# A change to a kernel

A Trainium2 kernel in Tile for eight cores. Each change is traced through the code before it is run; then its result is given, and at the end why.

## The inputs

From the reference program:

~~~python
kernel_name = 'mk_decoder_preln_d1_seqx_r8_529eca'
~~~

The reference program's inputs, by name, type and shape, before any split over the cores:

~~~text
x: bfloat16 [4, 256, 128]
ctx_1024: bfloat16 [4, 1601, 128]
L0_attn_w_attn: bfloat16 [384, 128]
L0_attn_b_attn: bfloat16 [384]
L0_attn_w_proj: bfloat16 [128, 128]
L0_attn_b_proj: bfloat16 [128]
L0_xattn_Wq: bfloat16 [128, 128]
L0_xattn_bq: bfloat16 [128]
L0_xattn_Wk: bfloat16 [128, 128]
L0_xattn_bk: bfloat16 [128]
L0_xattn_Wv: bfloat16 [128, 128]
L0_xattn_bv: bfloat16 [128]
L0_xattn_Wo: bfloat16 [128, 128]
L0_xattn_bo: bfloat16 [128]
L0_ffn_router_w: bfloat16 [128, 8]
L0_ffn_router_b: bfloat16 [8]
L0_ffn_routed_w1: bfloat16 [8, 128, 64]
L0_ffn_routed_w3: bfloat16 [8, 128, 64]
L0_ffn_routed_w2: bfloat16 [8, 64, 128]
L0_ffn_shared_w1: bfloat16 [2, 128, 64]
L0_ffn_shared_w3: bfloat16 [2, 128, 64]
L0_ffn_shared_w2: bfloat16 [2, 64, 128]
~~~

## The kernel

This version passes the check below.

~~~python
import numpy as np
import ml_dtypes
import concourse.bass as bass
from concourse import mybir
BF = mybir.dt.bfloat16
F32 = mybir.dt.float32
ALU = mybir.AluOpType
ACTF = mybir.ActivationFunctionType
AX = mybir.AxisListType
D = 128
H = 16
HD = 8
NCTX = 1601
NKT = 13
EPS = 1e-5
MASKED = -1.0e30
FAR = -3.3e38
TAKEN = -3.0e38
PADV = -2.0e38
KEEP = 50
ISQ = 1.0 / float(np.sqrt(8.0))
N0, N1, N2, NC_ = 24, 40, 64, 104
NROWS = (N0, N1, N2)
def input_shard_spec():
    return {
        "x": (("core_a", "core_b"), None, None),
        "ctx_1024": (("core_a", "core_b"), None, None),
    }
def _const_tables():
    a = np.zeros((8, 128, 256 + 4 * NC_), np.float32)
    b = np.zeros((8, 128, 256 + 128 + 256 + 256), np.float32)
    t = np.arange(128)[:, None]
    j = np.arange(128)[None, :]
    for pid in range(8):
        par = pid % 2
        r = np.arange(64)
        tok = 2 * r + par
        strict = ((j < t) & (j > 0)).astype(np.float32)
        sel = (t == tok[None, :]).astype(np.float32)
        lneg = -(t < tok[None, :]).astype(np.float32)
        z40, z64 = np.zeros((128, 40)), np.zeros((128, 64))
        sel_b = np.concatenate([sel, z40], 1)
        l_b = np.concatenate([lneg, z40], 1)
        l_a = np.concatenate([z64 - 1, lneg[:, 24:]], 1)
        sel_a = np.concatenate([z64, sel[:, 24:]], 1)
        a[pid] = np.concatenate([np.eye(128), strict, sel_b, l_b, l_a, sel_a], 1)
        first = np.ones((128, 128)) * (j > 0)
        smask1 = np.concatenate([first, (j < t).astype(np.float32)], 1)
        cz = (j > tok[:, None])
        eye = (j == tok[:, None])
        def rows(m):
            o = np.zeros((128, m.shape[1]), np.float32)
            o[: m.shape[0]] = m
            return o
        pen0 = rows(cz[:24] * MASKED)
        pen = rows(np.concatenate([
            np.concatenate([np.zeros((64, 128)), cz * FAR], 1),
            np.concatenate([cz[24:] * FAR, np.full((40, 128), FAR)], 1)], 0))
        ney = rows(np.concatenate([
            np.concatenate([np.ones((64, 128)), 1 - eye], 1),
            np.concatenate([1 - eye[24:], np.ones((40, 128))], 1)], 0) * MASKED)
        b[pid] = np.concatenate([smask1, pen0, pen, ney], 1)
    return a.astype(ml_dtypes.bfloat16), b.astype(ml_dtypes.bfloat16)
def kernel(tc, ins, outs):
    nc = tc.nc
    V, S, G, T, SP = nc.vector, nc.scalar, nc.gpsimd, nc.tensor, nc.sync
    out = outs[0]
    ta, tb = _const_tables()
    dca = nc.inline_tensor(ta, name="cst_a")
    dcb = nc.inline_tensor(tb, name="cst_b")
    from contextlib import ExitStack
    es = ExitStack()
    cp = es.enter_context(tc.sbuf_pool(name="cp", bufs=1))
    wk = es.enter_context(tc.sbuf_pool(name="wk", bufs=2))
    pb = es.enter_context(tc.sbuf_pool(name="pb", bufs=4))
    psc = es.enter_context(tc.psum_pool(name="psc", bufs=2))
    pso = es.enter_context(tc.psum_pool(name="pso", bufs=1))
    psx = es.enter_context(tc.psum_pool(name="psx", bufs=1))
    pss = es.enter_context(tc.psum_pool(name="pss", bufs=2))
    pools = {"c": (psc, 2), "o": (pso, 1), "x": (psx, 1), "s": (pss, 1)}
    def bc(ap, shape):
        return ap.to_broadcast(shape)
    def ps(tag, dt=F32):
        pool, banks = pools[tag]
        return pool.tile([128, banks * (512 if dt == F32 else 1024)], dt, name=f"ps_{tag}", tag=f"ps_{tag}")
    hmask = cp.tile([128, H], F32, name="hmask")
    G.memset(hmask[:], ISQ)
    G.affine_select(out=hmask[:], in_=hmask[:], pattern=[[-HD, H]], compare_op=ALU.is_ge, fill=0.0, base=0, channel_multiplier=1)
    G.affine_select(out=hmask[:], in_=hmask[:], pattern=[[HD, H]], compare_op=ALU.is_ge, fill=0.0, base=HD - 1, channel_multiplier=-1)
    hm = {}
    for r in (4, 2):
        t = cp.tile([128, H // r, r], F32, name=f"hmx{r}")
        G.tensor_copy(t[:], hmask[:].rearrange("p (a r) -> p a r", r=r))
        o = cp.tile([128, r], F32, name=f"hm{r}")
        hm[r] = (t, o)
    mhalf = cp.tile([128, 2], F32, name="mhalf")
    G.memset(mhalf[:], -0.5)
    epsc = cp.tile([128, 1], F32, name="epsc")
    V.memset(epsc[:], EPS)
    junk = cp.tile([128, 512], BF, name="junk")
    V.memset(junk[:], 0.0)
    brow = cp.tile([128, 7, D], BF, name="brow")
    V.memset(brow[:], 0.0)
    rrow = cp.tile([128, 8], BF, name="rrow")
    V.memset(rrow[:], 0.0)
    ones = cp.tile([128, 128], BF, name="ones")
    V.memset(ones[:], 1.0)
    S.preload_act_table_set("natural_log_exp_and_others")
    x_sb = cp.tile([128, 2, D], BF, name="x_sb")
    SP.dma_start(out=x_sb[:], in_=ins["x"][0].rearrange("(t p) d -> p t d", p=128))
    wa = cp.tile([128, 3, D], BF, name="wa")
    S.dma_start(out=wa[:], in_=ins["L0_attn_w_attn"].rearrange("(c p) i -> p c i", p=128))
    pid = SP.partition_id()
    ca = cp.tile([128, 256 + 4 * NC_], BF, name="ca")
    SP.dma_start(out=ca[:], in_=dca[bass.ds(pid, 1), :, :].rearrange("o p f -> (o p) f"))
    ident, smask0 = ca[:, 0:128], ca[:, 128:256]
    selb, lb, la, sela = (ca[:, 256 + i * NC_:256 + (i + 1) * NC_] for i in range(4))
    sel = selb[:, 0:64]
    S.dma_start(out=brow[0:1, 0:3, :], in_=ins["L0_attn_b_attn"].rearrange("(o c d) -> o c d", o=1, c=3))
    ctxm = cp.tile([128, 12, D], BF, name="ctxm")
    SP.dma_start(out=ctxm[:], in_=ins["ctx_1024"][0, 0:1536, :].rearrange("(p k) d -> p k d", k=12))
    ctxr = cp.tile([65, D], BF, name="ctxr")
    S.dma_start(out=ctxr[:], in_=ins["ctx_1024"][0, 1536:1601, :])
    wx = cp.tile([128, 5, D], BF, name="wx")
    SP.dma_start(out=wx[:, 0, :], in_=ins["L0_xattn_Wk"][:, :])
    SP.dma_start(out=wx[:, 1, :], in_=ins["L0_xattn_Wv"][:, :])
    cb = cp.tile([128, 896], BF, name="cb")
    SP.dma_start(out=cb[:], in_=dcb[bass.ds(pid, 1), :, :].rearrange("o p f -> (o p) f"))
    smask1, pen0, pen, ney = cb[:, 0:256], cb[:, 256:384], cb[:, 384:640], cb[:, 640:896]
    SP.dma_start(out=wx[:, 2, :], in_=ins["L0_attn_w_proj"][:, :])
    SP.dma_start(out=wx[:, 3, :], in_=ins["L0_xattn_Wq"][:, :])
    SP.dma_start(out=wx[:, 4, :], in_=ins["L0_xattn_Wo"][:, :])
    for k, nm in ((3, "L0_xattn_bq"), (4, "L0_xattn_bk"), (5, "L0_xattn_bv"), (6, "L0_xattn_bo")):
        G.dma_start(out=brow[0:1, k, :], in_=ins[nm].rearrange("(o d) -> o d", o=1))
    prow = cp.tile([128, D], BF, name="prow")
    G.memset(prow[:], 0.0)
    G.dma_start(out=prow[0:1, :], in_=ins["L0_attn_b_proj"].rearrange("(o d) -> o d", o=1))
    G.dma_start(out=rrow[0:1, :], in_=ins["L0_ffn_router_b"].rearrange("(o d) -> o d", o=1))
    va = cp.tile([128, 2, H, 9], BF, name="va")
    G.memset(va[:, :, :, 8:9], 1.0)
    vc = cp.tile([128, NKT, 8, 17], BF, name="vc")
    G.memset(vc[:, :, :, 16:17], 1.0)
    work = cp.tile([128, 264], F32, name="work")
    G.memset(work[:, 256:264], PADV)
    mkc = cp.tile([128, 256], BF, name="mkc")
    G.memset(mkc[:], 0.0)
    rw = cp.tile([128, 8], BF, name="rw")
    G.dma_start(out=rw[:], in_=ins["L0_ffn_router_w"][:, :])
    w1 = cp.tile([128, 10, 64], BF, name="w1")
    w3 = cp.tile([128, 10, 64], BF, name="w3")
    w2 = cp.tile([128, 5, D], BF, name="w2")
    SP.dma_start(out=w1[:, 0:8, :], in_=ins["L0_ffn_routed_w1"].rearrange("e d h -> d e h"))
    SP.dma_start(out=w1[:, 8:10, :], in_=ins["L0_ffn_shared_w1"].rearrange("e d h -> d e h"))
    SP.dma_start(out=w3[:, 0:8, :], in_=ins["L0_ffn_routed_w3"].rearrange("e d h -> d e h"))
    SP.dma_start(out=w3[:, 8:10, :], in_=ins["L0_ffn_shared_w3"].rearrange("e d h -> d e h"))
    SP.dma_start(out=w2[:, 0:4, :], in_=ins["L0_ffn_routed_w2"].rearrange("e h d -> (e h) d").rearrange("(a q) d -> q a d", q=128))
    SP.dma_start(out=w2[:, 4, :], in_=ins["L0_ffn_shared_w2"].rearrange("e h d -> (e h) d"))
    identf = cp.tile([128, 128], F32, name="identf")
    def ln_stats(srcs, n, pool=False):
        k = len(srcs)
        st = wk.tile([128, k, 6], F32, name="ln_st", tag="ln_st")
        mv = wk.tile([128, k, 2], F32, name="ln_mv", tag="ln_mv")
        for t, s in enumerate(srcs):
            V.bn_stats(st[:n, t, :], s)
            V.bn_aggr(mv[:n, t, :], st[:n, t, :])
        rs = wk.tile([128, k], F32, name="ln_rs", tag="ln_rs")
        if pool:
            G.tensor_scalar(rs[:n], mv[:n, :, 1], EPS, None, ALU.add)
            G.tensor_tensor(rs[:n], rs[:n], mhalf[:n, 0:k], ALU.pow)
        else:
            S.activation(rs[:n], mv[:n, :, 1], ACTF.Ln, bias=epsc[:n], scale=1.0)
            S.activation(rs[:n], rs[:n], ACTF.Exp, scale=-0.5)
        return mv, rs
    def layernorm(src, n, name, pool=False):
        mv, rs = ln_stats([src], n, pool)
        xn = wk.tile([128, D], BF, name=name, tag="xn")
        V.tensor_scalar(xn[:n], src, mv[:n, 0, 0:1], rs[:n, 0:1], ALU.subtract, ALU.mult)
        return xn
    def self_pv(po, ptile, n, kt, first, last):
        for h in range(H):
            mm = T.matmul(po[:n, h * 9:(h + 1) * 9], lhsT=ptile[:, h, 0:n], rhs=va[:, kt, h, :],
                          start=(first and h == 0), stop=last, skip_group_check=True)
        return mm
    E = mybir.EngineType
    with tc.manual_schedule(engines={E.PE, E.DVE, E.Activation}):
        pj = ps("c")
        for _ in range(8):
            T.matmul(pj[:, 0:512], lhsT=junk[:, 0:128], rhs=junk[:], start=True, stop=True)
        mv, rs = ln_stats([x_sb[:, 0, :], x_sb[:, 1, :]], 128)
        xn1 = cp.tile([128, 2, D], BF, name="xn1")
        for t in range(2):
            V.tensor_scalar(xn1[:, t, :], x_sb[:, t, :], mv[:, t, 0:1], rs[:, t:t + 1], ALU.subtract, ALU.mult)
        pt = ps("c", BF)
        for c in range(3):
            T.transpose(pt[:, c * 128:(c + 1) * 128], wa[:, c, :], ident)
        waT = cp.tile([128, 3, D], BF, name="waT")
        S.copy(waT[:].rearrange("p a b -> p (a b)"), pt[:, 0:384])
        bcf = cp.tile([128, 6], F32, name="bcf")
        pbc = ps("s")
        for c in range(3):
            T.matmul(pbc[:, c:c + 1], lhsT=brow[:, c, :], rhs=ones[:, 0:1], start=True, stop=True)
        S.copy(bcf[:, 0:3], pbc[:, 0:3])
        pt = ps("x", BF)
        for t in range(2):
            T.transpose(pt[:, t * 128:(t + 1) * 128], xn1[:, t, :], ident)
        xnT = cp.tile([128, 256], BF, name="xnT")
        V.tensor_copy(xnT[:], pt[:, 0:256])
        po = ps("s")
        for t in range(2):
            T.matmul(po[:, t * 64:(t + 1) * 64], lhsT=xn1[:, t, :], rhs=sel, start=True, stop=True)
        xnTo = cp.tile([128, 128], BF, name="xnTo")
        S.copy(xnTo[:], po[:, 0:128])
        pk = ps("o")
        T.matmul(pk[:, 0:256], lhsT=waT[:, 1, :], rhs=xnT[:], start=True, stop=True)
        pq = ps("x")
        T.matmul(pq[0:8, 0:256], lhsT=waT[:, 0, 0:8], rhs=xnT[:], start=True, stop=True)
        pqo = ps("s")
        T.matmul(pqo[:, 0:128], lhsT=waT[:, 0, :], rhs=xnTo[:], start=True, stop=True)
        for _ in range(2):
            T.matmul(pj[:, 0:512], lhsT=junk[:, 0:128], rhs=junk[:], start=True, stop=True)
        kT = cp.tile([128, 256], BF, name="kT")
        S.activation(kT[:], pk[:, 0:256], ACTF.Identity, bias=bcf[:, 1:2], scale=1.0)
        q0T = cp.tile([8, 256], BF, name="q0T")
        V.tensor_scalar(q0T[:], pq[0:8, 0:256], bcf[0:8, 0:1], ISQ, ALU.add, ALU.mult)
        def build_bd(bd, src_ps, bias, n):
            V.scalar_tensor_tensor(
                bd, bc(src_ps.unsqueeze(1), [128, H, n]), bias,
                bc(hmask[:].unsqueeze(2), [128, H, n]), ALU.add, ALU.mult)
        bd0 = cp.tile([128, H, N0], BF, name="bd0")
        build_bd(bd0[:], pqo[:, 0:N0], bcf[:, 0:1], N0)
        psr = ps("s")
        T.matmul(psr[:, 0:128], lhsT=q0T[:, 0:128], rhs=kT[0:8, 0:128], start=True, stop=True)
        psr_last = T.matmul(psr[:, 128:384], lhsT=q0T[:, 128:256], rhs=kT[0:8, :], start=True, stop=True)
        for _ in range(2):
            T.matmul(pj[:, 0:512], lhsT=junk[:, 0:128], rhs=junk[:], start=True, stop=True)
        s0 = cp.tile([128, 128], BF, name="s0")
        V.scalar_tensor_tensor(s0[:], psr[:, 0:128], 0.0, smask0, ALU.max, ALU.mult)
        s1 = cp.tile([128, 256], BF, name="s1")
        V.scalar_tensor_tensor(s1[:], psr[:, 128:384], 0.0, smask1, ALU.max, ALU.mult)
        pf = ps("c")
        T.matmul(pf[:NC_, 0:128], lhsT=la, rhs=s0[:], start=True, stop=False)
        T.matmul(pf[:NC_, 0:128], lhsT=lb, rhs=s1[:, 0:128], start=False, stop=True)
        T.matmul(pf[:NC_, 128:256], lhsT=lb, rhs=s1[:, 128:256], start=True, stop=True)
        V.tensor_tensor(work[:NC_, 0:256], pf[:NC_, 0:256], pen[:NC_, :], ALU.add)
        psf0 = cp.tile([128, H, N0], BF, name="psf0")
        sc0 = ps("s")
        sc0o = sc0[:, 0:H * N0]
        T.matmul(sc0o, lhsT=kT[:, 0:128], rhs=bd0[:], start=True, stop=False)
        T.matmul(sc0o, lhsT=pen0, rhs=bc(ident[:, 0:N0].unsqueeze(1), [128, H, N0]), start=False, stop=False)
        sc0_last = T.matmul(sc0o, lhsT=s0[:], rhs=bc(lb[:, 0:N0].unsqueeze(1), [128, H, N0]), start=False, stop=True)
        S.activation(psf0[:].rearrange("p h i -> p (h i)"), sc0o, ACTF.Exp)
        pv = ps("c")
        for t in range(2):
            T.matmul(pv[:, t * 128:(t + 1) * 128], lhsT=xnT[:, t * 128:(t + 1) * 128], rhs=waT[:, 2, :], start=True, stop=True)
        S.copy(va[:, :, :, 0:8], pv[:, 0:256].rearrange("p (t a b) -> p t a b", t=2, a=H))
        wxT = cp.tile([128, 5, D], BF, name="wxT")
        pt = ps("x", BF)
        for c in range(5):
            T.transpose(pt[:, c * 128:(c + 1) * 128], wx[:, c, :], ident)
        S.copy(wxT[:].rearrange("p a b -> p (a b)"), pt[:, 0:640])
        po_first = ps("o")
        pv0_last = self_pv(po_first, psf0, N0, 0, True, True)
    with tc.issue_after(pv0_last.ins):
        pbc = ps("x")
        for c in range(3):
            T.matmul(pbc[:, c:c + 1], lhsT=brow[:, 3 + c, :], rhs=ones[:, 0:1], start=True, stop=True)
        S.copy(bcf[:, 3:6], pbc[:, 0:3])
    qoT = cp.tile([128, 128], F32, name="qoT")
    V.tensor_scalar(qoT[:], pqo[:, 0:128], bcf[:, 0:1], None, ALU.add)
    bdc = cp.tile([128, H, NC_], BF, name="bdc")
    for a, b, n in ((0, 64, N2), (64, 24, N1)):
        G.tensor_tensor(bdc[:, :, a:a + n], bc(qoT[:, b:b + n].unsqueeze(1), [128, H, n]),
                        bc(hmask[:].unsqueeze(2), [128, H, n]), ALU.mult)
    G.tensor_copy(identf[:], ident)
    for r in (4, 2):
        t, o = hm[r]
        V.tensor_reduce(o[:], t[:].rearrange("p a r -> p r a"), AX.X, ALU.max)
        V.tensor_scalar(o[:], o[:], 0.0, None, ALU.is_gt)
    WkT, WvT, WpT, WqT, WoT = (wxT[:, c, :] for c in range(5))
    def attn_pv(po, ptile, n, vv, first, last, rows=128):
        r = 4 if n <= 32 else 2
        wv = (r // 2) * 17
        for q in range(16 // r):
            m = 128 if q * r * n + 128 <= 16 * n else r * n
            T.matmul(po[:m, q * wv:(q + 1) * wv], lhsT=ptile[:rows, q * r * n:q * r * n + m],
                     rhs=vv[:rows, q * (r // 2):(q + 1) * (r // 2), :].rearrange("p a b -> p (a b)"),
                     start=(first and q == 0), stop=last, skip_group_check=True)
    def attn_out(po, n, bv, wT, row, extras, tag, early=False):
        def residual():
            px = ps("s" if early else tag)
            T.matmul(px[:n, 0:D], lhsT=ones[:, 0:n], rhs=row, start=True, stop=False)
            for l, rh in extras:
                T.matmul(px[:n, 0:D], lhsT=l, rhs=rh, start=False, stop=False)
            return px
        if early:
            px = residual()
        r = 4 if n <= 32 else 2
        rn = r * n
        pr = po[:, 0:136].rearrange("p (a b) -> p a b", b=17)
        rc = wk.tile([128, 8], F32, name="rc", tag="rc" + tag)
        V.reciprocal(rc[:rn], pr[:rn, :, 16])
        y = wk.tile([128, 8, 16], BF, name="y", tag="y" + tag)
        V.tensor_tensor(y[:rn], pr[:rn, :, 0:16], bc(rc[:rn].unsqueeze(2), [rn, 8, 16]), ALU.mult)
        pt = ps(tag, BF)
        T.transpose(pt[:, 0:rn], y[:rn].rearrange("p a b -> p (a b)"), ident[:rn, :rn])
        ym = wk.tile([128, r, n], BF, name="ym", tag="ym" + tag)
        V.scalar_tensor_tensor(ym[:], pt[:, 0:rn].rearrange("p (r n) -> p r n", r=r), bv,
                               bc(hm[r][1][:].unsqueeze(2), [128, r, n]), ALU.add, ALU.mult)
        if not early:
            px = residual()
        for m in range(r):
            T.matmul(px[:n, 0:D], lhsT=ym[:, m, :], rhs=wT, start=False, stop=(m == r - 1))
        return px
    def self_out(po, n, extras, name, ta, tb):
        pr = po[:, 0:144].rearrange("p (a b) -> p a b", b=9)
        rc = wk.tile([128, H], F32, name="rcs", tag="rcs")
        V.reciprocal(rc[:n], pr[:n, :, 8])
        y = wk.tile([128, H, 8], BF, name="ys", tag="ys")
        V.tensor_tensor(y[:n], pr[:n, :, 0:8], bc(rc[:n].unsqueeze(2), [n, H, 8]), ALU.mult)
        pt = ps(ta, BF)
        T.transpose(pt[:, 0:n], y[:n].rearrange("p a b -> p (a b)"), ident[:n, :n])
        yt = wk.tile([128, n], BF, name="yt", tag="yt")
        V.tensor_scalar(yt[:], pt[:, 0:n], bcf[:, 2:3], None, ALU.add)
        px = ps(tb)
        T.matmul(px[:n, 0:D], lhsT=ones[:, 0:n], rhs=prow[:], start=True, stop=False)
        for l, rh in extras:
            T.matmul(px[:n, 0:D], lhsT=l, rhs=rh, start=False, stop=False)
        T.matmul(px[:n, 0:D], lhsT=yt[:], rhs=WpT, start=False, stop=True)
        xn = layernorm(px[:n, 0:D], n, "xn2")
        x1 = cp.tile([128, D], F32, name=name)
        S.copy(x1[:n], px[:n, 0:D])
        pt = ps(ta, BF)
        T.transpose(pt[:, 0:n], xn[:n], ident[:n, :n])
        xt = wk.tile([128, n], BF, name="xt2", tag="xt2")
        V.tensor_copy(xt[:, 0:n], pt[:, 0:n])
        pq = ps(tb)
        T.matmul(pq[:, 0:n], lhsT=WqT, rhs=xt[:, 0:n], start=True, stop=True)
        return x1, pq
    def self_attn_first():
        n = N0
        x1, pq = self_out(po_first, n, [(sel[:, 0:n], x_sb[:, 0, :])], "x1_0", "x", "o")
        bdx = cp.tile([128, H, n], BF, name="bdx0")
        qx0 = cp.tile([128, N0], F32, name="qx0")
        S.activation(qx0[:], pq[:, 0:n], ACTF.Identity, bias=bcf[:, 3:4], scale=1.0)
        G.tensor_tensor(bdx[:], bc(qx0[:].unsqueeze(1), [128, H, n]), bc(hmask[:].unsqueeze(2), [128, H, n]), ALU.mult)
        return x1, bdx
    def prune():
        n = NC_
        for r in range((KEEP + 7) // 8):
            mx = wk.tile([128, 8], F32, name="mx", tag="mx")
            V.max(mx[:n], work[:n])
            left = KEEP - 8 * r
            if left < 8:
                V.memset(mx[:n, left:8], PADV)
            V.match_replace(work[:n], mx[:n], work[:n], TAKEN)
        V.scalar_tensor_tensor(mkc[:n, :], work[:n, 0:256], TAKEN, ney[:n, :], ALU.not_equal, ALU.mult)
    def self_attn_rest():
        p0 = pb.tile([128, H, NC_], BF, name="psc0", tag="psc0", bufs=1)
        p1 = pb.tile([128, H, N2], BF, name="psc1", tag="psc1", bufs=1)
        def b3(ap, hb, n):
            return bc(ap.unsqueeze(1), [128, hb, n])
        for u in range(4):
            sc = ps("s")
            h0 = u * 4
            o = sc[:, 0:4 * NC_]
            T.matmul(o, lhsT=s0[:], rhs=b3(la, 4, NC_), start=True, stop=False)
            T.matmul(o, lhsT=s1[:, 0:128], rhs=b3(lb, 4, NC_), start=False, stop=False)
            T.matmul(o, lhsT=kT[:, 0:128], rhs=bdc[:, h0:h0 + 4, :], start=False, stop=False)
            T.matmul(o, lhsT=mkc[:, 0:128], rhs=b3(ident[:, 0:NC_], 4, NC_), start=False, stop=True)
            S.activation(p0[:, h0:h0 + 4, :].rearrange("p h i -> p (h i)"), o, ACTF.Exp)
        for u in range(2):
            sc = ps("s")
            h0 = u * 8
            o = sc[:, 0:512]
            T.matmul(o, lhsT=s1[:, 128:256], rhs=b3(lb[:, 0:N2], 8, N2), start=True, stop=False)
            T.matmul(o, lhsT=kT[:, 128:256], rhs=bdc[:, h0:h0 + 8, 0:N2], start=False, stop=False)
            T.matmul(o, lhsT=mkc[:, 128:256], rhs=b3(ident[:, 0:N2], 8, N2), start=False, stop=True)
            S.activation(p1[:, h0:h0 + 8, :].rearrange("p h i -> p (h i)"), o, ACTF.Exp)
        po = ps("x")
        self_pv(po, p0, NC_, 0, True, False)
        self_pv(po, p1, N2, 1, False, True)
        x1, pq = self_out(po, NC_, [(selb, x_sb[:, 1, :]), (sela, x_sb[:, 0, :])], "x1_c", "s", "s")
        bdx2 = cp.tile([128, H, N2], BF, name="bdx2")
        bdx1 = cp.tile([128, H, N1], BF, name="bdx1")
        build_bd(bdx2[:], pq[:, 0:N2], bcf[:, 3:4], N2)
        build_bd(bdx1[:], pq[:, N2:NC_], bcf[:, 3:4], N1)
        return x1, bdx2, bdx1
    ctxT = cp.tile([128, NKT * 128], BF, name="ctxT")
    kcT = cp.tile([128, NKT * 128], BF, name="kcT")
    def ctx_prep():
        pt = ps("c", BF)
        for k in range(NKT):
            o = k * 128
            if k < 12:
                T.transpose(pt[:, o:o + 128], ctxm[:, k, :], ident)
            else:
                T.transpose(pt[:, o:o + 65], ctxr[:], ident[0:65, 0:65])
        S.copy(ctxT[:, 0:1024], pt[:, 0:1024])
        S.copy(ctxT[:, 1024:NCTX], pt[:, 1024:NCTX])
        for a, b in ((0, 512), (512, 1024), (1024, NCTX)):
            pk = ps("c")
            for c in range(a, b, 512):
                e = min(c + 512, b)
                T.matmul(pk[:, c - a:e - a], lhsT=WkT, rhs=ctxT[:, c:e], start=True, stop=True)
            S.activation(kcT[:, a:b], pk[:, 0:b - a], ACTF.Identity, bias=bcf[:, 4:5], scale=1.0)
        for tl in (range(0, 4), range(4, 8), range(8, 12), range(12, 13)):
            pv = ps("c")
            m = 128 if tl[0] < 12 else 65
            for i, k in enumerate(tl):
                T.matmul(pv[:m, i * 128:(i + 1) * 128], lhsT=ctxT[:, k * 128:k * 128 + m], rhs=WvT, start=True, stop=True)
            S.copy(vc[:m, tl[0]:tl[-1] + 1, :, 0:16], pv[:m, 0:len(tl) * 128].rearrange("p (t a b) -> p t a b", t=len(tl), a=8))
    def cross_attn(gi, bd):
        n = NROWS[gi]
        hb = 16 if n <= 32 else 8
        nb = 16 // hb
        upt = 2 // nb
        w = hb * n
        po = ps("o")
        pend = []
        def flush(keep):
            while len(pend) > keep:
                kt, p, rows = pend.pop(0)
                attn_pv(po, p, n, vc[:, kt], kt == 0, kt == NKT - 1, rows)
        for k0 in range(0, NKT, upt):
            kk = list(range(k0, min(k0 + upt, NKT)))
            rows = 128 if kk[0] < 12 else 65
            sc = ps("c")
            for i, k in enumerate(kk):
                for b in range(nb):
                    o = (i * nb + b) * 512
                    T.matmul(sc[:rows, o:o + w], lhsT=kcT[:, k * 128:k * 128 + rows],
                             rhs=bd[:, b * hb:(b + 1) * hb, :], start=True, stop=True)
            p = pb.tile([128, upt, 16 * n], BF, name=f"px{gi}", tag=f"px{gi}")
            m = len(kk) * nb
            S.activation(p[:rows, 0:len(kk), :].rearrange("p u (b w) -> p (u b) w", w=w),
                         sc[:rows].rearrange("p (b w) -> p b w", w=512)[:, 0:m, 0:w], ACTF.Exp)
            flush(upt)
            for i, k in enumerate(kk):
                pend.append((k, p[:, i, :], rows))
        flush(0)
        return po
    def cross_out(gi, po, x1, k, k0, tag):
        n = NROWS[gi]
        px = attn_out(po, n, bcf[:, 5:6], WoT, brow[:, 6, :], [(identf[:k, k0:k0 + n], x1[:k])], tag, gi == 1)
        return px
    mine = cp.tile([64, 3, D], BF, name="mine")
    G.memset(mine[:], 0.0)
    def moe(gi, px):
        n = NROWS[gi]
        tail = gi == 1
        tag = "c" if tail else "x"
        xn = layernorm(px[:n, 0:D], n, "xn3", not tail)
        pt = ps(tag, BF)
        T.transpose(pt[:, 0:n], xn[:n], ident[:n, :n])
        xt = wk.tile([128, n], BF, name="xt3", tag="xt3")
        V.tensor_copy(xt[:, 0:n], pt[:, 0:n])
        x2 = cp.tile([128, D], F32, name=f"x2_{gi}")
        V.tensor_copy(x2[:n], px[:n, 0:D])
        pl = ps("o" if tail else "x")
        T.matmul(pl[:n, 0:8], lhsT=ones[:, 0:n], rhs=rrow[:], start=True, stop=False)
        T.matmul(pl[:n, 0:8], lhsT=xt[:, 0:n], rhs=rw[:], start=False, stop=True)
        mx = wk.tile([128, 8], F32, name="rmx", tag="rmx")
        lg = wk.tile([128, 16], F32, name="lg", tag="lg")
        if tail:
            V.max(mx[:n], pl[:n, 0:8])
            V.tensor_scalar(lg[:n, 0:8], pl[:n, 0:8], mx[:n, 0:1], None, ALU.subtract)
            V.memset(mx[:n, 2:8], PADV)
            V.match_replace(lg[:n, 8:16], mx[:n], pl[:n, 0:8], TAKEN)
        else:
            raw = wk.tile([128, 8], F32, name="raw", tag="raw")
            V.tensor_copy(raw[:n], pl[:n, 0:8])
            V.max(mx[:n], raw[:n])
            V.tensor_scalar(lg[:n, 0:8], raw[:n], mx[:n, 0:1], None, ALU.subtract)
            V.memset(mx[:n, 2:8], PADV)
            V.match_replace(lg[:n, 8:16], mx[:n], raw[:n], TAKEN)
        ge = wk.tile([128, 8], F32, name="rge", tag="rge")
        S.activation(ge[:n], lg[:n, 0:8], ACTF.Exp)
        gs = wk.tile([128, 1], F32, name="rgs", tag="rgs")
        V.scalar_tensor_tensor(ge[:n], lg[:n, 8:16], TAKEN, ge[:n], ALU.is_equal, ALU.mult, accum_out=gs[:n])
        V.reciprocal(gs[:n], gs[:n])
        gt = wk.tile([128, 8, 64], BF, name="rgt", tag="rgt")
        if tail:
            S.activation(gt[:n], bc(ge[:n].unsqueeze(2), [n, 8, 64]), ACTF.Copy, scale=gs[:n])
        else:
            G.tensor_scalar(gt[:n], bc(ge[:n].unsqueeze(2), [n, 8, 64]), gs[:n], None, ALU.mult)
        pa, pb_ = ps("s"), ps("s")
        w = 5 * n
        p1, p3 = pa[:, 0:w], pb_[:, 0:w]
        for a in range(5):
            T.matmul(p1[:, a * n:(a + 1) * n], lhsT=w1[:, 2 * a:2 * a + 2, :].rearrange("p a b -> p (a b)"), rhs=xt[:, 0:n], start=True, stop=True)
        for a in range(5):
            T.matmul(p3[:, a * n:(a + 1) * n], lhsT=w3[:, 2 * a:2 * a + 2, :].rearrange("p a b -> p (a b)"), rhs=xt[:, 0:n], start=True, stop=True)
        th = wk.tile([128, w], F32, name="th", tag="th")
        sl = wk.tile([128, w], F32, name="sl", tag="sl")
        hh = wk.tile([128, w], BF, name="hh", tag="hh")
        if tail:
            S.activation(th[:], p1, ACTF.Tanh, scale=0.5)
            V.scalar_tensor_tensor(sl[:], th[:], 1.0, p1, ALU.add, ALU.mult)
            V.scalar_tensor_tensor(hh[:], sl[:], 0.5, p3, ALU.mult, ALU.mult)
        else:
            S.activation(th[:], p1, ACTF.Exp, scale=-1.0)
            V.tensor_scalar(th[:], th[:], 1.0, None, ALU.add)
            V.reciprocal(th[:], th[:])
            V.tensor_tensor(sl[:], th[:], p1, ALU.mult)
            V.tensor_tensor(hh[:], sl[:], p3, ALU.mult)
        pg = ps(tag)
        for a in range(4):
            T.matmul(pg[:, a * n:(a + 1) * n], lhsT=gt[:n, 2 * a:2 * a + 2, :].rearrange("p a b -> p (a b)"), rhs=ident[:n, 0:n], start=True, stop=True)
        V.tensor_tensor(hh[:, 0:4 * n], hh[:, 0:4 * n], pg[:, 0:4 * n], ALU.mult)
        py = ps(tag)
        for i, a in enumerate((4, 0, 1, 2, 3)):
            T.matmul(py[:n, 0:D], lhsT=hh[:, a * n:(a + 1) * n], rhs=w2[:, a, :], start=(i == 0), stop=(i == 4))
        V.tensor_tensor(mine[:n, gi, :], py[:n, 0:D], x2[:n], ALU.add)
    prune()
    x1a, bdx0 = self_attn_first()
    with tc.issue_after(pv0_last.ins):
        ctx_prep()
    with tc.issue_after(pv0_last.ins):
        x1c, bdx2, bdx1 = self_attn_rest()
    po0 = cross_attn(0, bdx0)
    px0 = cross_out(0, po0, x1a, N0, 0, "x")
    moe(0, px0)
    po2 = cross_attn(2, bdx2)
    px2 = cross_out(2, po2, x1c, N2, 0, "x")
    moe(2, px2)
    po1 = cross_attn(1, bdx1)
    px1 = cross_out(1, po1, x1c, NC_, N2, "c")
    moe(1, px1)
    every = cp.tile([64, 3, 8, D], BF, name="every")
    with tc.collective(replica_groups=[list(range(8))], shared_outs=[every[:]], sems=1) as cc:
        (recv,) = cc.sems
        cc.remote_dma_broadcast_einops(every[:], mine[:], remote_sem=recv, repeat="R p g f -> S p g R f")
        cc.wait_inc(recv, 16, acquire=[every[:]])
    ov = out[:, :, :].rearrange("b (r two) d -> r b (two d)", two=2)
    engs = [SP, S, SP]
    for gi, r0 in ((0, 0), (1, 24), (2, 64)):
        n = NROWS[gi]
        engs[gi].dma_start(out=ov[r0:r0 + n], in_=every[:n, gi, :, :].rearrange("p (b two) d -> p b (two d)", two=2))
    es.close()
~~~

## The check

Each version is built for the chip and then run in the instruction-level simulator with its race detector on. The run must end, and the outputs must be finite and agree with the reference within bounds. A version can fail by a data race, a semaphore race, a deadlock, NaN or inf, wrong values, a read of memory that it has not written, or a refusal by the build. The simulator fills memory that was never written with NaN and refuses most reads of bytes that still belong to an earlier tile. Tile gives a tile its slot at its first write; tiles of one tag take their slots in the order in which the code first writes them, while other ready work may be reordered; a deadlock over slots is found when the kernel is built. The race detector takes semaphore waits and drains, with what follows from them, as order. Queue order serves between TensorE's matmuls and transposes, except in the row-tile case below; on another engine it does not order a compute instruction's write after an earlier compute instruction's read, whatever the distance. It also counts as data races, when nothing orders them, two engines on one PSUM bank and 32-partition quadrant, reads included; two matmuls from different row tiles of one tiling mode into one bank and quadrant; and two Pool instructions in which different Q7 cores both read or both write the same 16 partitions, the cores being counted from each operand's start partition. A wait on an engine's compute instruction covers its earlier compute instructions. Most reads of SBUF or PSUM bytes last written under another tensor's name are refused, padding included.

## Change 1, to the kernel above

~~~diff
--- before.py
+++ after.py
@@ -285,32 +285,6 @@
             T.matmul(po[:m, q * wv:(q + 1) * wv], lhsT=ptile[:rows, q * r * n:q * r * n + m],
                      rhs=vv[:rows, q * (r // 2):(q + 1) * (r // 2), :].rearrange("p a b -> p (a b)"),
                      start=(first and q == 0), stop=last, skip_group_check=True)
-    def attn_out(po, n, bv, wT, row, extras, tag, early=False):
-        def residual():
-            px = ps("s" if early else tag)
-            T.matmul(px[:n, 0:D], lhsT=ones[:, 0:n], rhs=row, start=True, stop=False)
-            for l, rh in extras:
-                T.matmul(px[:n, 0:D], lhsT=l, rhs=rh, start=False, stop=False)
-            return px
-        if early:
-            px = residual()
-        r = 4 if n <= 32 else 2
-        rn = r * n
-        pr = po[:, 0:136].rearrange("p (a b) -> p a b", b=17)
-        rc = wk.tile([128, 8], F32, name="rc", tag="rc" + tag)
-        V.reciprocal(rc[:rn], pr[:rn, :, 16])
-        y = wk.tile([128, 8, 16], BF, name="y", tag="y" + tag)
-        V.tensor_tensor(y[:rn], pr[:rn, :, 0:16], bc(rc[:rn].unsqueeze(2), [rn, 8, 16]), ALU.mult)
-        pt = ps(tag, BF)
-        T.transpose(pt[:, 0:rn], y[:rn].rearrange("p a b -> p (a b)"), ident[:rn, :rn])
-        ym = wk.tile([128, r, n], BF, name="ym", tag="ym" + tag)
-        V.scalar_tensor_tensor(ym[:], pt[:, 0:rn].rearrange("p (r n) -> p r n", r=r), bv,
-                               bc(hm[r][1][:].unsqueeze(2), [128, r, n]), ALU.add, ALU.mult)
-        if not early:
-            px = residual()
-        for m in range(r):
-            T.matmul(px[:n, 0:D], lhsT=ym[:, m, :], rhs=wT, start=False, stop=(m == r - 1))
-        return px
     def self_out(po, n, extras, name, ta, tb):
         pr = po[:, 0:144].rearrange("p (a b) -> p a b", b=9)
         rc = wk.tile([128, H], F32, name="rcs", tag="rcs")
@@ -439,75 +413,89 @@
                 pend.append((k, p[:, i, :], rows))
         flush(0)
         return po
-    def cross_out(gi, po, x1, k, k0, tag):
-        n = NROWS[gi]
-        px = attn_out(po, n, bcf[:, 5:6], WoT, brow[:, 6, :], [(identf[:k, k0:k0 + n], x1[:k])], tag, gi == 1)
-        return px
     mine = cp.tile([64, 3, D], BF, name="mine")
     G.memset(mine[:], 0.0)
-    def moe(gi, px):
+    def finish(gi, po, x1, k, k0, tags):
+        tp, tx, tl, t1, t3, tg, ty = tags
         n = NROWS[gi]
         tail = gi == 1
-        tag = "c" if tail else "x"
-        xn = layernorm(px[:n, 0:D], n, "xn3", not tail)
-        pt = ps(tag, BF)
+        r = 4 if n <= 32 else 2
+        rn = r * n
+        px = ps(tx)
+        T.matmul(px[:n, 0:D], lhsT=ones[:, 0:n], rhs=brow[:, 6, :], start=True, stop=False)
+        T.matmul(px[:n, 0:D], lhsT=identf[:k, k0:k0 + n], rhs=x1[:k], start=False, stop=False)
+        pr = po[:, 0:136].rearrange("p (a b) -> p a b", b=17)
+        rc = wk.tile([128, 8], F32, name="rc", tag="rc")
+        V.reciprocal(rc[:rn], pr[:rn, :, 16])
+        y = wk.tile([128, 8, 16], BF, name="y", tag="y")
+        V.tensor_tensor(y[:rn], pr[:rn, :, 0:16], bc(rc[:rn].unsqueeze(2), [rn, 8, 16]), ALU.mult)
+        yield
+        pt = ps(tp, BF)
+        T.transpose(pt[:, 0:rn], y[:rn].rearrange("p a b -> p (a b)"), ident[:rn, :rn])
+        ym = wk.tile([128, r, n], BF, name="ym", tag="ym")
+        V.scalar_tensor_tensor(ym[:], pt[:, 0:rn].rearrange("p (r n) -> p r n", r=r), bcf[:, 5:6],
+                               bc(hm[r][1][:].unsqueeze(2), [128, r, n]), ALU.add, ALU.mult)
+        yield
+        for m in range(r):
+            T.matmul(px[:n, 0:D], lhsT=ym[:, m, :], rhs=WoT, start=False, stop=(m == r - 1))
+        mv, rs = ln_stats([px[:n, 0:D]], n, not tail)
+        yield
+        if not tail:
+            yield
+        xn = wk.tile([128, D], BF, name="xn3", tag="xn")
+        V.tensor_scalar(xn[:n], px[:n, 0:D], mv[:n, 0, 0:1], rs[:n, 0:1], ALU.subtract, ALU.mult)
+        x2 = cp.tile([128, D], F32, name=f"x2_{gi}")
+        V.tensor_copy(x2[:n], px[:n, 0:D])
+        if not tail:
+            yield
+        pt = ps(tp, BF)
         T.transpose(pt[:, 0:n], xn[:n], ident[:n, :n])
         xt = wk.tile([128, n], BF, name="xt3", tag="xt3")
         V.tensor_copy(xt[:, 0:n], pt[:, 0:n])
-        x2 = cp.tile([128, D], F32, name=f"x2_{gi}")
-        V.tensor_copy(x2[:n], px[:n, 0:D])
-        pl = ps("o" if tail else "x")
+        yield
+        pl = ps(tl)
         T.matmul(pl[:n, 0:8], lhsT=ones[:, 0:n], rhs=rrow[:], start=True, stop=False)
         T.matmul(pl[:n, 0:8], lhsT=xt[:, 0:n], rhs=rw[:], start=False, stop=True)
-        mx = wk.tile([128, 8], F32, name="rmx", tag="rmx")
-        lg = wk.tile([128, 16], F32, name="lg", tag="lg")
-        if tail:
-            V.max(mx[:n], pl[:n, 0:8])
-            V.tensor_scalar(lg[:n, 0:8], pl[:n, 0:8], mx[:n, 0:1], None, ALU.subtract)
-            V.memset(mx[:n, 2:8], PADV)
-            V.match_replace(lg[:n, 8:16], mx[:n], pl[:n, 0:8], TAKEN)
-        else:
-            raw = wk.tile([128, 8], F32, name="raw", tag="raw")
-            V.tensor_copy(raw[:n], pl[:n, 0:8])
-            V.max(mx[:n], raw[:n])
-            V.tensor_scalar(lg[:n, 0:8], raw[:n], mx[:n, 0:1], None, ALU.subtract)
-            V.memset(mx[:n, 2:8], PADV)
-            V.match_replace(lg[:n, 8:16], mx[:n], raw[:n], TAKEN)
-        ge = wk.tile([128, 8], F32, name="rge", tag="rge")
-        S.activation(ge[:n], lg[:n, 0:8], ACTF.Exp)
-        gs = wk.tile([128, 1], F32, name="rgs", tag="rgs")
-        V.scalar_tensor_tensor(ge[:n], lg[:n, 8:16], TAKEN, ge[:n], ALU.is_equal, ALU.mult, accum_out=gs[:n])
-        V.reciprocal(gs[:n], gs[:n])
-        gt = wk.tile([128, 8, 64], BF, name="rgt", tag="rgt")
-        if tail:
-            S.activation(gt[:n], bc(ge[:n].unsqueeze(2), [n, 8, 64]), ACTF.Copy, scale=gs[:n])
-        else:
-            G.tensor_scalar(gt[:n], bc(ge[:n].unsqueeze(2), [n, 8, 64]), gs[:n], None, ALU.mult)
-        pa, pb_ = ps("s"), ps("s")
         w = 5 * n
-        p1, p3 = pa[:, 0:w], pb_[:, 0:w]
+        p1 = ps(t1)
+        p3 = ps(t3)
         for a in range(5):
             T.matmul(p1[:, a * n:(a + 1) * n], lhsT=w1[:, 2 * a:2 * a + 2, :].rearrange("p a b -> p (a b)"), rhs=xt[:, 0:n], start=True, stop=True)
         for a in range(5):
             T.matmul(p3[:, a * n:(a + 1) * n], lhsT=w3[:, 2 * a:2 * a + 2, :].rearrange("p a b -> p (a b)"), rhs=xt[:, 0:n], start=True, stop=True)
+        mx = wk.tile([128, 8], F32, name="rmx", tag="rmx")
+        lg = wk.tile([128, 16], F32, name="lg", tag="lg")
+        V.max(mx[:n], pl[:n, 0:8])
+        V.tensor_scalar(lg[:n, 0:8], pl[:n, 0:8], mx[:n, 0:1], None, ALU.subtract)
+        V.memset(mx[:n, 2:8], PADV)
+        V.match_replace(lg[:n, 8:16], mx[:n], pl[:n, 0:8], TAKEN)
+        ge = wk.tile([128, 8], F32, name="rge", tag="rge")
+        gs = wk.tile([128, 1], F32, name="rgs", tag="rgs")
+        gt = wk.tile([128, 8, 64], BF, name="rgt", tag="rgt")
         th = wk.tile([128, w], F32, name="th", tag="th")
         sl = wk.tile([128, w], F32, name="sl", tag="sl")
         hh = wk.tile([128, w], BF, name="hh", tag="hh")
+        S.activation(ge[:n], lg[:n, 0:8], ACTF.Exp)
+        V.scalar_tensor_tensor(ge[:n], lg[:n, 8:16], TAKEN, ge[:n], ALU.is_equal, ALU.mult, accum_out=gs[:n])
+        V.reciprocal(gs[:n], gs[:n])
+        S.activation(th[:], p1[:, 0:w], ACTF.Tanh, scale=0.5)
+        geb = bc(ge[:n].unsqueeze(2), [n, 8, 64])
         if tail:
-            S.activation(th[:], p1, ACTF.Tanh, scale=0.5)
-            V.scalar_tensor_tensor(sl[:], th[:], 1.0, p1, ALU.add, ALU.mult)
-            V.scalar_tensor_tensor(hh[:], sl[:], 0.5, p3, ALU.mult, ALU.mult)
+            S.activation(gt[:n], geb, ACTF.Copy, scale=gs[:n])
         else:
-            S.activation(th[:], p1, ACTF.Exp, scale=-1.0)
-            V.tensor_scalar(th[:], th[:], 1.0, None, ALU.add)
-            V.reciprocal(th[:], th[:])
-            V.tensor_tensor(sl[:], th[:], p1, ALU.mult)
-            V.tensor_tensor(hh[:], sl[:], p3, ALU.mult)
-        pg = ps(tag)
+            G.tensor_scalar(gt[:n], geb, gs[:n], None, ALU.mult)
+        V.scalar_tensor_tensor(sl[:], th[:], 1.0, p1[:, 0:w], ALU.add, ALU.mult)
+        V.scalar_tensor_tensor(hh[:], sl[:], 0.5, p3[:, 0:w], ALU.mult, ALU.mult)
+        yield
+        if not tail:
+            yield
+            yield
+        pg = ps(tg)
         for a in range(4):
             T.matmul(pg[:, a * n:(a + 1) * n], lhsT=gt[:n, 2 * a:2 * a + 2, :].rearrange("p a b -> p (a b)"), rhs=ident[:n, 0:n], start=True, stop=True)
         V.tensor_tensor(hh[:, 0:4 * n], hh[:, 0:4 * n], pg[:, 0:4 * n], ALU.mult)
-        py = ps(tag)
+        yield
+        py = ps(ty)
         for i, a in enumerate((4, 0, 1, 2, 3)):
             T.matmul(py[:n, 0:D], lhsT=hh[:, a * n:(a + 1) * n], rhs=w2[:, a, :], start=(i == 0), stop=(i == 4))
         V.tensor_tensor(mine[:n, gi, :], py[:n, 0:D], x2[:n], ALU.add)
@@ -518,14 +506,44 @@
     with tc.issue_after(pv0_last.ins):
         x1c, bdx2, bdx1 = self_attn_rest()
     po0 = cross_attn(0, bdx0)
-    px0 = cross_out(0, po0, x1a, N0, 0, "x")
-    moe(0, px0)
-    po2 = cross_attn(2, bdx2)
-    px2 = cross_out(2, po2, x1c, N2, 0, "x")
-    moe(2, px2)
-    po1 = cross_attn(1, bdx1)
-    px1 = cross_out(1, po1, x1c, NC_, N2, "c")
-    moe(1, px1)
+    with tc.manual_schedule(engines={E.PE, E.DVE, E.Activation}):
+        S.preload_act_table_set("exp_and_others")
+        side = [finish(0, po0, x1a, N0, 0, ("x", "x", "x", "s", "s", "x", "x"))]
+        next(side[0])
+        pend = []
+        po = {2: ps("o")}
+        def flush():
+            gi, kt, p, rows = pend.pop(0)
+            attn_pv(po[gi], p, NROWS[gi], vc[:, kt], kt == 0, kt == NKT - 1, rows)
+            if gi == 2 and kt == NKT - 1:
+                side.append(finish(2, po[2], x1c, N2, 0, ("x", "x", "x", "s", "o", "x", "x")))
+                next(side[-1])
+        for gi, bd in ((2, bdx2), (1, bdx1)):
+            n = NROWS[gi]
+            w = 8 * n
+            for kt in range(NKT):
+                rows = 128 if kt < 12 else 65
+                sc = ps("c")
+                for b in range(2):
+                    T.matmul(sc[:rows, b * 512:b * 512 + w], lhsT=kcT[:, kt * 128:kt * 128 + rows],
+                             rhs=bd[:, b * 8:(b + 1) * 8, :], start=True, stop=True)
+                p = pb.tile([128, H * n], BF, name=f"px{gi}", tag=f"px{gi}")
+                S.activation(p[:rows].rearrange("p (b w) -> p b w", w=w),
+                             sc[:rows].rearrange("p (b w) -> p b w", w=512)[:, :, 0:w], ACTF.Exp)
+                for g in list(side):
+                    if next(g, "end") == "end":
+                        side.remove(g)
+                if pend:
+                    if gi == 1 and kt == 1:
+                        po[1] = ps("s")
+                    flush()
+                pend.append((gi, kt, p, rows))
+        flush()
+        side.append(finish(1, po[1], x1c, NC_, N2, ("c", "s", "o", "c", "c", "x", "x")))
+        while side:
+            for g in list(side):
+                if next(g, "end") == "end":
+                    side.remove(g)
     every = cp.tile([64, 3, 8, D], BF, name="every")
     with tc.collective(replica_groups=[list(range(8))], shared_outs=[every[:]], sems=1) as cc:
         (recv,) = cc.sems
~~~

### Trace

1. Hunks in order.
 - Hunk 1 deletes `attn_out`, the helper that chose between an early and a late `residual()`.
 - Hunk 2a deletes `cross_out`, and `moe` becomes the generator `finish(gi, po, x1, k, k0, tags)`. Seven PSUM tags are passed in, `px` is opened first, and tags `rc`, `y`, `ym` in `wk` lose their suffix.
 - Hunk 2b: the non-tail path drops `raw`, reads `pl` directly, and uses Tanh in place of Exp plus reciprocal.
 - Hunk 3 puts cross attention for groups 2 and 1 in a `manual_schedule` block. `p` is now one key tile of `[128, H*n]`, `po[2]` uses tag `o`, `po[1]` uses tag `s`, and `finish` generators are stepped once per key tile.

2. PSUM slots. `pools` gives `c` two banks with `bufs=2`, `o` one bank with `bufs=1`, `x` one bank with `bufs=1`, and `s` one bank with `bufs=2`. That is 4 + 1 + 1 + 2 = 8 banks, which is all of PSUM by the Trainium skill's PSUM page. The change adds no tag to these pools. The tag `ps_x` therefore has exactly one slot, whatever the dtype of the tile.

3. Removed helper. For groups 0 and 2 the old code had `early=False`. It allocated `pt = ps(tag, BF)`, transposed into it, and read it into `ym`. Only then did `px = residual()` make the first write of `px`. With tag `x`, `pt` had no accessor left when `px` needed the slot. Only group 1 opened `px` first, and it did so in tag `s` while `pt` used `c`. The tag separation was thus paired with the early order.

4. `finish(0, ...)` tags. The call passes `("x", "x", "x", "s", "s", "x", "x")`, and the unpacking is `tp, tx, tl, t1, t3, tg, ty = tags`. So `tp = "x"` and `tx = "x"`. Do the lifetimes of `px` and the first `pt` overlap in that one slot?
 - `next(side[0])` runs to the first `yield`. `px = ps(tx)` is written by `T.matmul(px[:n, 0:D], lhsT=ones[:, 0:n], rhs=brow[:, 6, :], start=True, stop=False)`, then by the `identf` matmul with `stop=False`. `px` now owns the only `ps_x` slot.
 - The next step, in the trip `kt = 0` of group 2, has `pt = ps(tp, BF)` and `T.transpose(pt[:, 0:rn], ...)`, with rn = 4*24 = 96. That first write needs a `ps_x` slot.
 - `px` still has accessors ahead: the four `T.matmul(px[:n, 0:D], lhsT=ym[:, m, :], rhs=WoT, start=False, ...)`, then `bn_stats`, the `xn` subtraction and the `x2` copy.

5. Can the slot be released another way? The release of `px` depends on all its accessors. The WoT matmuls read `ym`, which `V.scalar_tensor_tensor(ym[:], pt[:, 0:rn]...)` makes from `pt`. So `pt` waits for `px` to be released, `px` waits for the WoT matmuls, these wait for `ym`, and `ym` waits for `pt`. The cycle is closed by data.
 Could reordering give `pt` the slot first? Tiles of one tag are first written in code order, and the code writes `px` before `pt`. The `manual_schedule` block also lists `E.PE`, so nothing suggests a swap. The cycle stands on every schedule and is found when the kernel is built.

6. `finish(2, ...)` has tags `("x", "x", "x", "s", "o", "x", "x")`, again `tp = tx = "x"`. With n = 64, r = 2, rn = 128 the same cycle recurs. `finish(1, ...)` has `("c", "s", "o", "c", "c", "x", "x")`: `pt` in `c` and `px` in `s` are separate, so that call is free of it.

7. Later uses of `x` in group 0. Second `pt`: by then `x2` and `xn` have read `px`, so its slot is free. `pl`: `xt` has read `pt`. `pg` comes after `pl` is read by `match_replace`, and `py` after `hh` reads `pg`. These are consecutive lifetimes and close.

8. Stepping count. The non-tail generator has ten yields; the first is consumed by `next(side[0])`. Trips kt = 0..8 reach yields 2 to 10 and trip kt = 9 ends it. `finish(2)` begins in the flush of group 1, kt = 0, steps at kt = 1..9 and ends at kt = 10. The two do not overlap, so sharing tags `rc`, `y`, `ym` raises no lifetime conflict.

9. Tags `o` and `s`. `po[2]` is first written at the flush in kt = 1's predecessor position (kt = 1 flushes key tile 0), after `V.reciprocal` and `V.tensor_tensor` of `finish(0)` have read `po0`. `po[1]` is first written at group 1, kt = 1, when `finish(0)` has released both `s` tiles. `finish(2)` then needs one `s` for `p1`, and `o` for `p3` after `po[2]` is read. `finish(1)` takes the other `s` for `px`. All fit.

10. The pipelined scores. `pend` holds at most one `p` when the next is made, against `bufs=4`. `attn_pv` slices `ptile[:rows, q*r*n : ... + m]`; for n = 40, r = 2, m is 128 while `q*80 + 128 <= 640`, so q = 7 ends at 640, within `H*n = 640`. Shapes close.

11. New operands. `V.max` and `V.match_replace` with `pl` in PSUM take one PSUM tensor each beside SBUF `mx`. `sl` reads `p1` and SBUF `th`; `hh` reads `p3` and SBUF `sl`. The ScalarE page puts tanh in `exp_and_others`. `0.5*(tanh(p1/2)+1)*p1` is the same SiLU. The Pool `gt` operation has SBUF operands only. No fault here.

12. Weighing. The `px`/`pt` cycle on the single `ps_x` slot is certain and is met during the build, ahead of any simulated access. No other fault was found. The forecast is a slot deadlock, first at the transpose into `pt` in `finish(0)`.

Verdict before the run: it deadlocks (chance of passing: 3 in 100).

### Result

The version deadlocked.

~~~text
concourse.bass_interp.DeadlockException: Deadlock detected!
Tile ps_x_624 (needed by I-625, InstMatmult from kernel.py::434) is waiting for a slot of tag 'ps_x' (without tag= or offset=, a tile's tag is its name) of pool 'psx' (bufs=1); all of that tag's slots are held by ps_x_611.
If the tiles on a line above must be live at the same time, raise bufs= for their tag or give some of them another tag.
Core 0, ins I-627, InstTensorScalarPtr from kernel.py::436 deadlocked waiting for instruction I-625, InstMatmult from kernel.py::434 to complete in instruction I-627
Core 0, ins I-629, InstMatmult from kernel.py::528 deadlocked waiting for instruction I-625, InstMatmult from kernel.py::434 to start in instruction I-629
Core 0, ins I-630, InstMatmult from kernel.py::528 deadlocked waiting for instruction I-629, InstMatmult from kernel.py::528 to start in instruction I-630
Core 0, ins I-632, InstActivation from kernel.py::531 deadlocked waiting for instruction I-630, InstMatmult from kernel.py::528 to complete in instruction I-632
Core 0, ins I-632, InstActivation from kernel.py::531 deadlocked waiting for instruction I-629, InstMatmult from kernel.py::528 to complete in instruction I-632
Core 0, ins I-633, InstMatmult from kernel.py::440 deadlocked waiting for instruction I-627, InstTensorScalarPtr from kernel.py::436 to complete in instruction I-633
Core 0, ins I-633, InstMatmult from kernel.py::440 deadlocked waiting for instruction I-630, InstMatmult from kernel.py::528 to start in instruction I-633
Core 0, ins I-634, InstMatmult from kernel.py::440 deadlocked waiting for instruction I-627, InstTensorScalarPtr from kernel.py::436 to complete in instruction I-634
Core 0, ins I-634, InstMatmult from kernel.py::440 deadlocked waiting for instruction I-633, InstMatmult from kernel.py::440 to start in instruction I-634
Core 0, ins I-635, InstMatmult from kernel.py::440 deadlocked waiting for instruction I-627, InstTensorScalarP
~~~

## Trying a fix

Steps 4 and 5 found this fault: ps_x_624, needed by I-625 at line 434, is `pt` in `finish(0)`, and ps_x_611 is `px`, holding the only `psx` slot. Step 6's `finish(2)` repeats it. A repair must give both `px` tiles another tag.

~~~diff
--- before.py
+++ after.py
@@ -509,5 +509,5 @@
     with tc.manual_schedule(engines={E.PE, E.DVE, E.Activation}):
         S.preload_act_table_set("exp_and_others")
-        side = [finish(0, po0, x1a, N0, 0, ("x", "x", "x", "s", "s", "x", "x"))]
+        side = [finish(0, po0, x1a, N0, 0, ("x", "s", "x", "s", "s", "x", "x"))]
         next(side[0])
         pend = []
@@ -517,5 +517,5 @@
             attn_pv(po[gi], p, NROWS[gi], vc[:, kt], kt == 0, kt == NKT - 1, rows)
             if gi == 2 and kt == NKT - 1:
-                side.append(finish(2, po[2], x1c, N2, 0, ("x", "x", "x", "s", "o", "x", "x")))
+                side.append(finish(2, po[2], x1c, N2, 0, ("x", "s", "x", "s", "o", "x", "x")))
                 next(side[-1])
         for gi, bd in ((2, bdx2), (1, bdx1)):
~~~

With `px` in `s`, `pt` gets the free `x` slot. In `finish(0)`, `p1` takes the second `s` slot and `p3` follows the reads of `px`. In `finish(2)`, `px` and `po[1]` fill both `s` slots, and `p1` takes the slot of `px` after `xn` and `x2` have read it; `p3` uses `o`. No bank is added. The remaining risk is a fault that the build stop hid, such as in the newly interleaved order; the slot counts close, so passing is likely. Chance of passing: 88 in 100.

The patched version passed the check.

The pass confirms that both `px` tiles, moved together to tag `s`, free the `x` slot for `pt` and that the remaining slots close; neither hunk was tested alone, and the patched version was not run on a chip. The try says that a repair must give both `px` tiles another tag, which is too strict: opening `px` only after `ym` has been made, as the old code did for groups 0 and 2, would break the same cycle. The patch cures the fault for the check and adds no wait beyond slot reuse. It gives up a spare `s` slot: `p3` in `finish(0)` and `p1` in `finish(2)` now need the slot of `px`.

## Why change 1 failed

A tag's slot is reused only after every access of its holder, and tiles of one tag are first written in code order; the second rule comes from the check. A tile that must outlive a second tile of its own one-slot tag therefore cannot give way to it. In the kernel before the change, groups 0 and 2 called `residual()` only after `pt` had been read, and group 1 kept the two tiles in different tags.

On a chip. The build stops while the instructions are being ordered, so no program exists and nothing reaches a chip.

The trace in hindsight. Steps 4 and 5 decided the case and hold. Recounts agree: 4 + 1 + 1 + 2 = 8 banks, rn = 96, ten yields for a non-tail group, and 640 as the end of the last slice. The second cycle, of step 6, was never run by itself, as the build stopped at the first; the patched version removes it with its second hunk. The slot findings of steps 7 to 9 were not tested by that stop. The patched version keeps those lines and the tags of `finish(1)`, changes only the tag of `px` in the other two calls, and passes.

To carry over. When a change moves the first write of a tile ahead of another tile that its later accesses depend on, check that the tiles of one tag that must be live together do not outnumber its `bufs=`, following the tag names through every call.
